# Transformer decoder block with self-attention, cross-attention mixing and a quantised feed-forward

A Trainium2 kernel in raw Bass, and a series of changes to it. Each change is traced through the code, then its result is given.

The kernel is written for five engines with explicit semaphores: sync moves data, gpsimd builds constants, splits weights and computes inverse square roots, tensor does matmuls and transposes, scalar does exponentials and copies, and vector does reductions and normalisation. Self-attention runs as a software pipeline over 64 head-and-batch steps, with cross-attention and feed-forward weight preparation placed beside its steps. A second loop over `NT` = 8 token tiles then applies the output projection of tiles 2 to 7, three layer norms, the cross-attention mix and the gated feed-forward with quantised activations. In that loop the vector engine works on tile `m` and on the feed-forward of tile `u = m - 1` in the same iteration. All PSUM use lies in one tensor `ps` of eight banks, and counts on semaphores such as `s_gate`, `s_up`, `s_sig`, `s_hid` and `s_ln` order the engines.

## The inputs

The reference program's inputs, by name, type and shape:

~~~text
x: float32 [4, 256, 256]
ctx_1024: float32 [4, 256, 128]
L0_attn_Wq: float32 [256, 2048]
L0_attn_Wk: float32 [256, 2048]
L0_attn_Wv: float32 [256, 2048]
L0_attn_Wproj: float32 [2048, 256]
L0_attn_q_rms_w: float32 [128]
L0_attn_k_rms_w: float32 [128]
L0_attn_subln_w: float32 [128]
L0_xattn_Wq: float32 [128, 128]
L0_xattn_bq: float32 [128]
L0_xattn_Wk: float32 [128, 128]
L0_xattn_bk: float32 [128]
L0_ffn_w_gate: float32 [1024, 256]
L0_ffn_w_up: float32 [1024, 256]
L0_ffn_w_down: float32 [256, 1024]
~~~

## The kernel

This version passes the check below.

~~~python
from contextlib import ExitStack
import numpy as np
import concourse.bass as bass
from concourse import mybir
F32 = mybir.dt.float32
F32R = mybir.dt.float32r
BF16 = mybir.dt.bfloat16
ALU = mybir.AluOpType
ACT = mybir.ActivationFunctionType
AX = mybir.AxisListType
P = 128
EPS = 1e-5
ROUND = 1.5 * 2.0 ** 23
BIG = 1e30
BANK = 512
def decoder_kernel(nc, x, ctx_in, wq, wk, wv, wproj, q_rms, k_rms, subln, xwq, xbq, xwk, xbk,
                   w_gate, w_up, w_down, out):
    B, T, C = x.shape
    D = q_rms.shape[0]
    H = wq.shape[1] // D
    CC = ctx_in.shape[2]
    F = w_gate.shape[0]
    TT = T // P
    KC = C // P
    FC = F // P
    NT = B * TT
    STEPS = H * B
    PAIR = 2 * B
    TRIPS = H // 2
    EARLY = -(-TT * H // 6)
    CROSS_STEP = 3
    FF_STEP = 5
    SPLITS = 3
    VW = D + 1
    S0, S1 = slice(0, P), slice(P, 3 * P)
    SLOPE0 = 2.0 ** -0.5
    assert D == P and CC == P and T == 2 * P and C == 2 * P and B == 4 and H % 2 == 0
    assert TRIPS == FC and FF_STEP + 3 == PAIR
    ctx = ExitStack()
    with ctx:
        def sb(name, shape, dt=F32):
            return ctx.enter_context(nc.sbuf_tensor(name, shape, dt))
        def sem(name):
            return ctx.enter_context(nc.semaphore(name))
        x_sb = sb("x_sb", [P, NT, C])
        xT_hi = sb("xT_hi", [P, KC, B * T], F32R)
        xT_lo = sb("xT_lo", [P, KC, B * T], F32R)
        w_raw = sb("w_raw", [P, 2, KC, 3, D])
        w_hi = sb("w_hi", [P, 2, KC * 3 * D], F32R)
        w_lo = sb("w_lo", [P, 2, KC * 3 * D], F32R)
        bias = sb("bias", [P, 2, 3 * P])
        wp = sb("wp", [P, H, C])
        yT = sb("yT", [P, STEPS, T])
        ident = sb("ident", [P, P])
        ident16 = sb("ident16", [P, P], BF16)
        ones = sb("ones", [P, P])
        minus_half = sb("minus_half", [P, TT])
        vecs = sb("vecs", [P, 7])
        bq_col, bk_col, qk_scale, sub_scale = vecs[:, 3:4], vecs[:, 4:5], vecs[:, 5:6], vecs[:, 6:7]
        sq = sb("sq", [P, TT, 2, D + 1])
        sqy = sb("sqy", [P, TT, VW])
        qk_sum, qk_rstd = sb("qk_sum", [P, TT, 2]), sb("qk_rstd", [P, TT, 2])
        y_sum, y_rstd = sb("y_sum", [P, TT]), sb("y_rstd", [P, TT])
        qk_n = sb("qk_n", [P, TT, 2, D])
        qT = sb("qT", [P, T])
        kT = sb("kT", [P, T])
        score = sb("score", [P, 3 * P])
        neg_max = sb("neg_max", [P, 2])
        prob = sb("prob", [P, 3 * P])
        pT = sb("pT", [P, 3 * P])
        v_sb = sb("v_sb", [P, B, TT, VW])
        y_n = sb("y_n", [P, TT, D])
        prep = yT[:].rearrange("p n t -> p (n t)")
        ctx_sb = prep[:, 0:NT * CC].rearrange("p (n c) -> p n c", n=NT)
        ctxT = prep[:, 1024:1024 + B * T]
        qcT = prep[:, 2048:2048 + B * T]
        kcT = prep[:, 3072:3072 + B * T]
        xw_sb = prep[:, 4096:4096 + 2 * CC].rearrange("p (a c) -> p a c", a=2)
        xwT = prep[:, 4352:4352 + 2 * CC].rearrange("p (a c) -> p a c", a=2)
        attn_sum = prep[:, 4608:4608 + NT]
        abs_w = prep[:, 5120:5120 + F]
        attn_raw = prep[:, 11264:11264 + NT * T].rearrange("p (n t) -> p n t", n=NT)
        attn = sb("attn", [P, NT, T])
        neg_xmax = sb("neg_xmax", [P, NT])
        wgT = sb("wgT", [P, KC, F], BF16)
        wuT = sb("wuT", [P, KC, F], BF16)
        wdT = sb("wdT", [P, FC, C], BF16)
        ff_raw = sb("ff_raw", [P, 3, FC * C])
        ff_round = sb("ff_round", [P, C])
        ff_q = sb("ff_q", [P, C], BF16)
        w_sum = sb("w_sum", [P, 6])
        w_total = sb("w_total", [P, 3])
        w_scale = sb("w_scale", [P, 3])
        w_inv = sb("w_inv", [P, 3])
        res = sb("res", [P, 3, C])
        stats = sb("stats", [P, 3, nc.vector.BN_STATS_DIM])
        mean_var = sb("mean_var", [P, 3, 2])
        var_eps = sb("var_eps", [P, 3])
        ln_rstd = sb("ln_rstd", [P, 3])
        x1 = sb("x1", [P, C])
        x2 = sb("x2", [P, 2, C])
        fin = sb("fin", [P, 2, C])
        x1T = sb("x1T", [P, KC, P])
        x_most, x_scale, x_inv, h_most, h_scale, h_inv, down_scale = (sb(n, [P, 1]) for n in (
            "x_most", "x_scale", "x_inv", "h_most", "h_scale", "h_inv", "down_scale"))
        gate_up_scale = sb("gate_up_scale", [P, 2])
        round_col, table = sb("round_col", [P, 1]), sb("table", [P, 1])
        x_round = sb("x_round", [P, C])
        xq = sb("xq", [P, C], BF16)
        xqT = sb("xqT", [P, KC, P], BF16)
        sig, hid, h_round = ff_raw[:, 0, 0:F], ff_raw[:, 0, F:2 * F], ff_raw[:, 1, 0:F]
        hq = sb("hq", [P, F], BF16)
        hT = sb("hT", [P, FC, P], BF16)
        ps = ctx.enter_context(nc.psum_tensor("ps", [P, 8, BANK], F32))
        ps_qT = ps[:, 2, 0:T]
        ps_kT = ps[:, 2, T:2 * T]
        ps_s = ps[:, 3, 0:3 * P]
        ps_pT = ps[:, 4, 0:3 * P]
        ps_y = ps[:, 5, 0:TT * VW].rearrange("p (t d) -> p t d", t=TT)
        ps_yT = ps[:, 6, 0:T]
        s_x = [sem("x_batch0_loaded"), sem("x_other_batches_loaded")]
        s_vec, s_ctx, s_xw, s_wp = (sem(n) for n in ("vecs_loaded", "ctx_loaded", "xw_loaded", "wp_loaded"))
        s_ff = [sem("w_gate_loaded"), sem("w_up_loaded"), sem("w_down_loaded")]
        s_wraw = [sem("w_raw_even_loaded"), sem("w_raw_odd_loaded")]
        s_const, s_split_hi, s_split, s_bias, s_vecs = (sem(n) for n in (
            "constants_set", "w_hi_split", "w_lo_split", "bias_set", "vecs_scaled"))
        s_xT, s_xhi, s_xlo = sem("x_turned"), sem("xT_hi_set"), sem("xT_lo_set")
        s_cp = [sem("ctx_queries_projected"), sem("ctx_keys_projected")]
        s_ct, s_ctc, s_qcb, s_kcb, s_en, s_xmax, s_xexp, s_attn = (sem(n) for n in (
            "ctx_turned", "ctxT_copied", "ctx_queries_biased", "ctx_keys_biased", "energies_done", "energies_max",
            "energies_exp", "cross_attention_set"))
        s_at, s_atc = sem("cross_attention_turned"), sem("cross_attention_copied")
        s_wabs_act = sem("ff_abs_summed_by_scalar")
        s_wabs, s_wsum, s_wsc, s_wr, s_wq, s_wt, s_wtc = (sem(n) for n in (
            "ff_abs_summed", "ff_abs_total", "ff_scales_set", "ff_rounded", "ff_quantised", "ff_turned", "ff_turned_copied"))
        s_qkv = [sem("qkv_tile0_done"), sem("qkv_tile1_done")]
        s_v = [sem("v_tile0_copied"), sem("v_tile1_copied")]
        s_sq = [sem("squares_tile0_done"), sem("squares_tile1_done")]
        s_ss = [sem("sums_tile0_done"), sem("sums_tile1_done")]
        s_rs = [sem("rstd_tile0_done"), sem("rstd_tile1_done")]
        s_ry = sem("y_rstd_done")
        s_qkn = [sem("qk_tile0_normed"), sem("qk_tile1_normed")]
        s_tqk, s_qkT, s_s, s_sc, s_p, s_tp, s_pT, s_y, s_sqy, s_ssy, s_yn, s_ty, s_yT = (sem(n) for n in (
            "qk_turned", "qkT_copied", "scores_done", "scores_biased", "probs_done", "probs_turned",
            "pT_copied", "y_done", "y_squared", "y_summed", "y_normed", "y_turned", "yT_copied"))
        s_mv = [sem(f"mean_var{i}_done") for i in range(3)]
        s_lnr = [sem(f"ln_rstd{i}_done") for i in range(3)]
        s_ln = [sem(f"layer_norm{i}_done") for i in range(3)]
        (s_o, s_t1, s_x1T, s_xm, s_xq, s_gus, s_tq, s_xqT, s_gate, s_up, s_sig, s_hid, s_hs, s_hr, s_hq, s_th, s_hT,
         s_dn) = (sem(n) for n in (
             "projected", "x1_turned", "x1T_copied", "cross_mixed", "x2_quantised", "gate_up_scale_set", "xq_turned",
             "xqT_copied", "gate_done", "up_done", "sigmoid_done", "hidden_done", "hidden_scale_set",
             "hidden_rounded", "hidden_quantised", "hidden_turned", "hT_copied", "down_done"))
        s_out = [sem("out_even_stored"), sem("out_odd_stored")]
        s_dve, s_pool = sem("dve_own_order"), sem("pool_own_order")
        x_d = x.rearrange("b (t p) c -> p (b t) c", p=P)
        out_d = out.rearrange("b (t p) c -> (b t) p c", p=P)
        w_d = [w.rearrange("(k p) n -> p k n", p=P) for w in (wq, wk, wv)]
        def wait(eng, semaphore, count):
            if not isinstance(count, int) or count > 0:
                eng.wait_ge(semaphore, count)
        def attention_steps(eng, step, depth):
            for j in range(PAIR):
                step(j, j // B, j, lambda k, n=j: n >= k, 0)
            with eng.Fori(1, TRIPS) as trip:
                for j in range(PAIR):
                    step(trip * PAIR + j, trip * 2 + j // B, j, lambda k: True, trip)
            for n in range(STEPS, STEPS + depth):
                step(n, n // B, n % PAIR, lambda k, n=n: n - k < STEPS, TRIPS)
        block = ctx.enter_context(nc.Block())
        @block.sync
        def _(sp):
            def load_w(h, r):
                for a in range(3):
                    sp.dma_start(w_raw[:, r, :, a, :], w_d[a][:, :, bass.ds(h * D, D)]).then_inc(s_wraw[r], 16)
            def load_ff(i):
                w = (w_gate, w_up, w_down)[i]
                sp.dma_start(ff_raw[:, i].rearrange("p (k c) -> p k c", c=w.shape[1]),
                             w.rearrange("(k p) c -> p k c", p=P)).then_inc(s_ff[i], 16)
            sp.dma_start(xw_sb[:, 0, :], xwq).then_inc(s_xw, 16)
            sp.dma_start(xw_sb[:, 1, :], xwk).then_inc(s_xw, 16)
            sp.dma_start(ctx_sb, ctx_in.rearrange("b (t p) c -> p (b t) c", p=P)).then_inc(s_ctx, 16)
            for n, (first, last) in enumerate(((0, 1), (1, B))):
                tiles = slice(TT * first, TT * last)
                sp.dma_start(x_sb[:, tiles, :], x_d[:, tiles, :]).then_inc(s_x[n], 16)
            load_w(0, 0)
            for n, v in ((3, xbq), (4, xbk), (0, q_rms), (1, k_rms), (2, subln)):
                sp.dma_start(vecs[:, n:n + 1], v.rearrange("(p a) -> p a", a=1)).then_inc(s_vec, 16)
            load_w(1, 1)
            load_ff(0)
            load_ff(1)
            load_ff(2)
            sp.dma_start(wp[:], wproj.rearrange("(h p) c -> p h c", p=P)).then_inc(s_wp, 16)
            with sp.Fori(1, TRIPS) as trip:
                for r in range(2):
                    sp.wait_ge(s_split, trip * (2 * SPLITS) + SPLITS * (r - 1))
                    load_w(trip * 2 + r, r)
            for u in range(NT):
                sp.wait_ge(s_ln[2], u + 1)
                sp.dma_start(out_d[u], fin[:, u % 2]).then_inc(s_out[u % 2], 16)
            for slot in range(2):
                sp.wait_ge(s_out[slot], 16 * NT // 2)
        @block.gpsimd
        def _(pool):
            pool.memset(ident[:], 0.0).then_inc(s_const, 1)
            pool.memset(ones[:], 1.0).then_inc(s_const, 1)
            pool.memset(minus_half[:], -0.5).then_inc(s_const, 1)
            pool.memset(round_col[:], ROUND).then_inc(s_const, 1)
            pool.wait_ge(s_const, 4)
            pool.affine_select(out=ident[:], in_=ident[:], compare_op=ALU.not_equal, fill=1.0, base=0,
                               pattern=[[-1, P]], channel_multiplier=1).then_inc(s_const, 1)
            pool.wait_ge(s_const, 5)
            pool.tensor_copy(ident16[:], ident[:]).then_inc(s_const, 1)
            pool.memset(v_sb[:, :, :, D:VW], float(np.sqrt(D * EPS))).then_inc(s_const, 1)
            pool.memset(sq[:, :, :, D:D + 1], D * EPS).then_inc(s_const, 1)
            def split(r, piece):
                cols = slice(piece * KC * D, (piece + 1) * KC * D)
                raw = w_raw[:, r].rearrange("p k a d -> p (k a d)")[:, cols]
                pool.tensor_scalar(w_hi[:, r, cols], raw, 1.0, 1.0, ALU.mult, ALU.mult).then_inc(s_split_hi, 1)
                return raw, w_lo[:, r, cols], w_hi[:, r, cols].bitcast(F32)
            def split_lo(raw, lo, hi):
                pool.tensor_tensor(lo, raw, hi, ALU.subtract).then_inc(s_split, 1)
            pool.iota(bias[:, 0, S0], pattern=[[-1, P]], base=0, channel_multiplier=1,
                      allow_small_or_imprecise_dtypes=True).then_inc(s_bias, 1)
            pool.iota(bias[:, 0, S1], pattern=[[-1, T]], base=P, channel_multiplier=1,
                      allow_small_or_imprecise_dtypes=True).then_inc(s_bias, 1)
            pool.wait_ge(s_bias, 2)
            pool.affine_select(out=bias[:, 0, S0], in_=bias[:, 0, S0], compare_op=ALU.is_ge, fill=BIG, base=0,
                               pattern=[[-1, P]], channel_multiplier=1).then_inc(s_bias, 1)
            pool.affine_select(out=bias[:, 0, S1], in_=bias[:, 0, S1], compare_op=ALU.is_ge, fill=BIG, base=P,
                               pattern=[[-1, T]], channel_multiplier=1).then_inc(s_bias, 1)
            pool.wait_ge(s_bias, 4)
            pool.tensor_scalar(bias[:, 1, :], bias[:, 0, :], SLOPE0 ** 2, 1.0, ALU.mult, ALU.mult).then_inc(s_bias, 1)
            pool.wait_ge(s_bias, 5)
            pool.tensor_scalar(bias[:, 0, :], bias[:, 0, :], SLOPE0, 1.0, ALU.mult, ALU.mult).then_inc(s_bias, 1)
            for r in range(2):
                pool.wait_ge(s_wraw[r], 48)
                for piece in range(SPLITS):
                    parts = split(r, piece)
                    pool.wait_ge(s_split_hi, r * SPLITS + piece + 1)
                    split_lo(*parts)
            def step(n, j, live, before=None):
                if before:
                    pool.wait_ge(*before)
                if live(3):
                    pool.wait_ge(s_ssy, n - 2)
                    wait(pool, s_yn, n - 3)
                    pool.tensor_tensor(y_rstd[:], y_sum[:], minus_half[:], ALU.pow).then_inc(s_ry, 1)
                if live(0):
                    for t in range(TT):
                        pool.wait_ge(s_ss[t], n + 1)
                        wait(pool, s_qkn[t], n)
                        pool.tensor_tensor(qk_rstd[:, t, :], qk_sum[:, t, :], minus_half[:], ALU.pow).then_inc(s_rs[t], 1)
            def next_head(b, r, hi_count):
                if b < SPLITS:
                    parts = split(r, b)
                    pool.wait_ge(s_split_hi, hi_count + b + 1)
                    split_lo(*parts)
                else:
                    pool.tensor_scalar(bias[:, r], bias[:, r], 0.5, 1.0, ALU.mult, ALU.mult).then_inc(s_bias, 1)
            for j in range(B):
                step(j, j, lambda k, n=j: n >= k)
            with pool.Fori(0, TRIPS - 1) as trip:
                for j in range(PAIR):
                    n, b, r = trip * PAIR + B + j, j % B, j // B
                    before = None
                    if b == 0:
                        before = s_wraw[r], trip * 48 + 96
                    if b == SPLITS:
                        before = s_sc, n - b
                    step(n, j, lambda k: True, before)
                    next_head(b, r, trip * (2 * SPLITS) + (2 + r) * SPLITS)
            for n in range(STEPS - B, STEPS + 3):
                step(n, n % PAIR, lambda k, n=n: n - k < STEPS)
            done = 0
            def rstd(i, u):
                nonlocal done
                done += 1
                pool.wait_ge(s_mv[i], u + 1)
                pool.tensor_scalar(var_eps[:, i:i + 1], mean_var[:, i, 1:2], 1.0, EPS, ALU.mult,
                                   ALU.add).then_inc(s_pool, 1)
                pool.wait_ge(s_pool, done)
                pool.tensor_tensor(ln_rstd[:, i:i + 1], var_eps[:, i:i + 1], minus_half[:, 0:1],
                                   ALU.pow).then_inc(s_lnr[i], 1)
            for m in range(NT + 1):
                if m < NT:
                    rstd(0, m)
                    rstd(1, m)
                if m > 0:
                    rstd(2, m - 1)
        @block.tensor
        def _(pe):
            pe.wait_ge(s_const, 8)
            def turn_x(b):
                pe.wait_ge(s_x[min(b, 1)], 16)
                wait(pe, s_xlo, b - 1)
                for k in range(KC):
                    for t in range(TT):
                        last = pe.transpose(ps[:, b % 2, k * T + t * P:k * T + (t + 1) * P],
                                            x_sb[:, b * TT + t, k * P:(k + 1) * P], ident[:])
                last.then_inc(s_xT, 1)
            pe.wait_ge(s_xw, 32)
            for a in range(2):
                last = pe.transpose(ps[:, 4, a * P:(a + 1) * P], xw_sb[:, a, :], ident[:])
            last.then_inc(s_ct, 1)
            pe.wait_ge(s_ctx, 16)
            for g in range(2):
                for i in range(4):
                    last = pe.transpose(ps[:, 5 + g, i * P:(i + 1) * P], ctx_sb[:, 4 * g + i, :], ident[:])
                last.then_inc(s_ct, 1)
            turn_x(0)
            turn_x(1)
            for a, banks in enumerate(((7, 4), (2, 3))):
                for g, bank in enumerate(banks):
                    pe.wait_ge(s_ctc, g + 2)
                    pe.matmul(ps[:, bank, :], xwT[:, a, :], ctxT[:, g * BANK:(g + 1) * BANK],
                              start=True, stop=True).then_inc(s_cp[a], 1)
            turn_x(2)
            turn_x(3)
            pe.wait_ge(s_qcb, 2)
            pe.wait_ge(s_kcb, 2)
            for b in range(B):
                for t in range(TT):
                    last = pe.matmul(ps[:, 4 + b, t * T:(t + 1) * T], qcT[:, b * T + t * P:b * T + (t + 1) * P],
                                     kcT[:, b * T:(b + 1) * T], start=True, stop=True)
                last.then_inc(s_en, 1)
            pe.wait_ge(s_xlo, B)
            def project(u, heads):
                b, t = u // TT, u % TT
                for h in heads:
                    if h == 0:
                        if u < 2:
                            pe.wait_ge(s_wp, 16)
                            pe.wait_ge(s_qkn[u], STEPS)
                        else:
                            pe.wait_ge(s_mv[0], u - 1)
                    if h in (0, H - 1):
                        pe.wait_ge(s_yT, h * B + b + 1)
                    last = pe.matmul(ps[:, u % 2, 0:C], yT[:, h * B + b, t * P:(t + 1) * P], wp[:, h, :],
                                     start=(h == 0), stop=(h == H - 1))
                    if h == H - 1:
                        last.then_inc(s_o, 1)
            def project_early(part):
                for i in range(part * EARLY, min((part + 1) * EARLY, TT * H)):
                    project(i // H, [i % H])
            def beside(n):
                if n == 2:
                    pe.wait_ge(s_xexp, NT)
                if n == 3:
                    pe.wait_ge(s_wabs, 3)
                    pe.wait_ge(s_wabs_act, 3)
                    pe.matmul(ps[:, 7, 0:6], ones[:], w_sum[:], start=True, stop=True).then_inc(s_wsum, 1)
            def turn_cross(b):
                pe.wait_ge(s_attn, b + 1)
                pe.wait_ge(s_wsc, 1)
                wait(pe, s_wtc, b + CROSS_STEP + 1 - FF_STEP)
                for k in range(TT):
                    for t in range(TT):
                        last = pe.transpose(ps[:, 7, k * T + t * P:k * T + (t + 1) * P],
                                            attn_raw[:, b * TT + t, k * P:(k + 1) * P], ident[:])
                last.then_inc(s_at, 1)
            def turn_ff(n, i, trip):
                unit = trip * 3 + i
                if isinstance(n, int):
                    pe.wait_ge(s_atc, n - CROSS_STEP)
                wait(pe, s_wtc, unit)
                pe.wait_ge(s_wq, unit + 1)
                turned = ps[:, 7, 0:P].bitcast(BF16)
                for k in range(2):
                    last = pe.transpose(turned[:, k * P:(k + 1) * P], ff_q[:, k * P:(k + 1) * P], ident16[:])
                last.then_inc(s_wt, 1)
            def step(n, head, j, live, trip):
                b, r = j % B, j // B
                if isinstance(n, int):
                    beside(n)
                def qkv(t):
                    if not live(0):
                        project_early((n - STEPS) * TT + t)
                        return
                    if b == 0 and t == 0:
                        pe.wait_ge(s_split, head * SPLITS + SPLITS)
                    wait(pe, s_qkn[t], n)
                    tok = slice(b * T + t * P, b * T + (t + 1) * P)
                    parts = [(xa, wa, k) for k in range(KC) for xa, wa in
                             ((xT_hi, w_hi), (xT_hi, w_lo), (xT_lo, w_hi))]
                    for i, (xa, wa, k) in enumerate(parts):
                        last = pe.matmul(ps[:, t, 0:3 * D], xa[:, k, tok], wa[:, r, k * 3 * D:(k + 1) * 3 * D],
                                         start=(i == 0), stop=(i == len(parts) - 1))
                    last.then_inc(s_qkv[t], 1)
                qkv(0)
                if live(1):
                    for t in range(TT):
                        pe.wait_ge(s_qkn[t], n)
                    wait(pe, s_qkT, n - 1)
                    for a, dst in enumerate((ps_qT, ps_kT)):
                        for t in range(TT):
                            last = pe.transpose(dst[:, t * P:(t + 1) * P], qk_n[:, t, a, :], ident[:])
                    last.then_inc(s_tqk, 1)
                if live(2):
                    pe.wait_ge(s_p, n - 1)
                    wait(pe, s_pT, n - 2)
                    for i in range(3):
                        last = pe.transpose(ps_pT[:, i * P:(i + 1) * P], prob[:, i * P:(i + 1) * P], ident[:])
                    last.then_inc(s_tp, 1)
                qkv(1)
                if live(1):
                    pe.wait_ge(s_qkT, n)
                    wait(pe, s_sc, n - 1)
                    pe.matmul(ps_s[:, S0], qT[:, 0:P], kT[:, 0:P], start=True, stop=True)
                    pe.matmul(ps_s[:, S1], qT[:, P:T], kT[:], start=True, stop=True).then_inc(s_s, 1)
                if live(2):
                    pe.wait_ge(s_pT, n - 1)
                    if live(3):
                        pe.wait_ge(s_yn, n - 2)
                    v = v_sb[:, (j - 2) % B]
                    pe.matmul(ps_y[:, 0, :], pT[:, 0:P], v[:, 0, :], start=True, stop=True)
                    pe.matmul(ps_y[:, 1, :], pT[:, P:2 * P], v[:, 0, :], start=True, stop=False)
                    pe.matmul(ps_y[:, 1, :], pT[:, 2 * P:3 * P], v[:, 1, :], start=False, stop=True).then_inc(s_y, 1)
                if live(0) and j >= FF_STEP:
                    turn_ff(n, j - FF_STEP, trip)
                if live(3):
                    pe.wait_ge(s_yn, n - 2)
                    wait(pe, s_yT, n - 3)
                    for t in range(TT):
                        last = pe.transpose(ps_yT[:, t * P:(t + 1) * P], y_n[:, t, :], ident[:])
                    last.then_inc(s_ty, 1)
                if isinstance(n, int) and CROSS_STEP <= n < CROSS_STEP + B:
                    turn_cross(n - CROSS_STEP)
            attention_steps(pe, step, 3)
            fills = (4, 2, 5, 2, 1)
            later = [(u, h) for u in range(TT, NT) for h in range(H)]
            assert sum(fills) * (NT - 1) >= len(later)
            turned = ps[:, 2, :].bitcast(BF16)
            for m in range(NT + 1):
                u = m - 1
                def fill(i):
                    for _ in range(min(fills[i], len(later))):
                        tile, head = later.pop(0)
                        project(tile, [head])
                fill(0)
                if m < NT:
                    b, t = m // TT, m % TT
                    pe.wait_ge(s_ln[0], m + 1)
                    if m == 0:
                        pe.wait_ge(s_yT, STEPS)
                    for k in range(KC):
                        last = pe.transpose(ps[:, 2, k * P:(k + 1) * P], x1[:, k * P:(k + 1) * P], ident[:])
                    last.then_inc(s_t1, 1)
                fill(1)
                if m < NT:
                    pe.wait_ge(s_x1T, m + 1)
                    wait(pe, s_mv[2], m - 1)
                    for k in range(KC):
                        last = pe.matmul(ps[:, 3, 0:T], x1T[:, k, :], attn[:, b * TT + k, :],
                                         start=(k == 0), stop=(k == KC - 1))
                    last.then_inc(s_xm, 1)
                fill(2)
                if m > 0:
                    pe.wait_ge(s_hq, u + 1)
                    for f in range(FC):
                        last = pe.transpose(turned[:, f * P:(f + 1) * P], hq[:, f * P:(f + 1) * P], ident16[:])
                    last.then_inc(s_th, 1)
                fill(3)
                if m > 0:
                    pe.wait_ge(s_hT, u + 1)
                    if m < NT:
                        pe.wait_ge(s_mv[1], m + 1)
                    for f in range(FC):
                        last = pe.matmul(ps[:, 3, 0:C], hT[:, f, :], wdT[:, f, :], start=(f == 0), stop=(f == FC - 1))
                    last.then_inc(s_dn, 1)
                if m < NT:
                    pe.wait_ge(s_xq, m + 1)
                    for k in range(KC):
                        last = pe.transpose(turned[:, k * P:(k + 1) * P], xq[:, k * P:(k + 1) * P], ident16[:])
                    last.then_inc(s_tq, 1)
                fill(4)
                if m < NT:
                    pe.wait_ge(s_xqT, m + 1)
                    pe.wait_ge(s_wtc, 3 * FC)
                    wait(pe, s_hid, m)
                    for i, (w, done) in enumerate(((wgT, s_gate), (wuT, s_up))):
                        for f in range(2):
                            for k in range(KC):
                                last = pe.matmul(ps[:, 4 + 2 * i + f, :], xqT[:, k, :], w[:, k, f * BANK:(f + 1) * BANK],
                                                 start=(k == 0), stop=(k == KC - 1))
                        last.then_inc(done, 1)
        @block.scalar
        def _(act):
            def x_hi(b):
                act.wait_ge(s_xT, b + 1)
                act.copy(xT_hi[:, :, b * T:(b + 1) * T],
                         ps[:, b % 2, :].rearrange("p (k t) -> p k t", k=KC)).then_inc(s_xhi, 1)
            act.wait_ge(s_ct, 1)
            act.copy(xwT.rearrange("p a c -> p (a c)"), ps[:, 4, 0:2 * P]).then_inc(s_ctc, 1)
            for g in range(2):
                act.wait_ge(s_ct, g + 2)
                act.copy(ctxT[:, g * BANK:(g + 1) * BANK], ps[:, 5 + g, :]).then_inc(s_ctc, 1)
            x_hi(0)
            x_hi(1)
            act.wait_ge(s_vec, 80)
            for g in range(2):
                act.wait_ge(s_cp[1], g + 1)
                act.activation(kcT[:, g * BANK:(g + 1) * BANK], ps[:, 2 + g, :], ACT.Identity,
                               bias=bk_col).then_inc(s_kcb, 1)
            x_hi(2)
            x_hi(3)
            def exponentials(b):
                act.wait_ge(s_xmax, b + 1)
                for t in range(TT):
                    i = b * TT + t
                    act.activation(attn_raw[:, i, :], ps[:, 4 + b, t * T:(t + 1) * T], ACT.Exp, bias=neg_xmax[:, i:i + 1],
                                   accum_out=attn_sum[:, i:i + 1]).then_inc(s_xexp, 1)
            def sum_ff(half):
                act.wait_ge(s_ff[half // 2], 16)
                act.activation(abs_w, ff_raw[:, half // 2, half % 2 * F:(half % 2 + 1) * F], ACT.Abs,
                               accum_out=w_sum[:, half:half + 1]).then_inc(s_wabs_act, 1)
            exponentials(0)
            exponentials(1)
            def step(n, head, j, live, trip):
                def squares(t):
                    act.wait_ge(s_qkv[t], n + 1)
                    wait(act, s_ss[t], n)
                    act.activation(sq[:, t, :, 0:D], ps[:, t, 0:2 * D].rearrange("p (a d) -> p a d", a=2),
                                   ACT.Square).then_inc(s_sq[t], 1)
                    if live(4) and t == 0:
                        act.wait_ge(s_y, n - 3)
                    act.copy(v_sb[:, j % B, t, 0:D], ps[:, t, 2 * D:3 * D]).then_inc(s_v[t], 1)
                if live(2):
                    act.wait_ge(s_sc, n - 1)
                    wait(act, s_tp, n - 2)
                    act.activation(prob[:, S0], score[:, S0], ACT.Exp, bias=neg_max[:, 0:1], scale=-1.0)
                    act.activation(prob[:, S1], score[:, S1], ACT.Exp, bias=neg_max[:, 1:2], scale=-1.0).then_inc(s_p, 1)
                if isinstance(n, int) and n == STEPS + 2:
                    act.activation(table[:], round_col[:], ACT.Sigmoid)
                if live(4):
                    act.wait_ge(s_ty, n - 3)
                    act.activation(yT[:, n - 4, :], ps_yT, ACT.Copy, scale=sub_scale).then_inc(s_yT, 1)
                if isinstance(n, int) and CROSS_STEP < n <= CROSS_STEP + B:
                    b = n - CROSS_STEP - 1
                    act.wait_ge(s_at, b + 1)
                    act.copy(attn[:, TT * b:TT * (b + 1), :].rearrange("p n t -> p (n t)"), ps[:, 7, :]).then_inc(s_atc, 1)
                if live(0):
                    squares(0)
                if live(1):
                    act.wait_ge(s_tqk, n)
                    wait(act, s_s, n - 1)
                    act.activation(qT[:], ps_qT, ACT.Copy, scale=qk_scale)
                    act.copy(kT[:], ps_kT).then_inc(s_qkT, 1)
                if live(0):
                    squares(1)
                if isinstance(n, int) and n < 2:
                    exponentials(n + 2)
                if isinstance(n, int) and n < 3:
                    wait(act, s_wabs_act, n)
                    sum_ff(n + 3)
                if live(2):
                    act.wait_ge(s_y, n - 1)
                    wait(act, s_ssy, n - 2)
                    act.activation(sqy[:], ps_y, ACT.Square).then_inc(s_sqy, 1)
                if live(0) and j >= FF_STEP:
                    i = j - FF_STEP
                    act.wait_ge(s_wt, trip * 3 + i + 1)
                    turned = ps[:, 7, 0:P].bitcast(BF16)
                    if i < 2:
                        act.copy((wgT, wuT)[i][:, :, bass.ds(trip * P, P)],
                                 turned.rearrange("p (k f) -> p k f", k=KC)).then_inc(s_wtc, 1)
                    else:
                        act.copy(wdT[:, bass.ds(trip, 1), :].rearrange("p a c -> p (a c)"), turned).then_inc(s_wtc, 1)
            attention_steps(act, step, 4)
            for m in range(NT + 1):
                u = m - 1
                if m < NT:
                    act.wait_ge(s_t1, m + 1)
                    act.copy(x1T[:].rearrange("p k t -> p (k t)"), ps[:, 2, 0:C]).then_inc(s_x1T, 1)
                if m > 0:
                    act.wait_ge(s_hs, u + 1)
                    wait(act, s_hq, u)
                    act.activation(h_round, hid, ACT.Identity, scale=h_inv[:], bias=round_col[:]).then_inc(s_hr, 1)
                    act.wait_ge(s_th, u + 1)
                    act.copy(hT[:].rearrange("p f t -> p (f t)"), ps[:, 2, :].bitcast(BF16)).then_inc(s_hT, 1)
                if m < NT:
                    act.wait_ge(s_tq, m + 1)
                    act.copy(xqT[:].rearrange("p k t -> p (k t)"), ps[:, 2, 0:P].bitcast(BF16)).then_inc(s_xqT, 1)
                    act.wait_ge(s_gate, m + 1)
                    act.wait_ge(s_gus, m + 1)
                    act.activation(sig, ps[:, 4:6, :].rearrange("p a f -> p (a f)"), ACT.Sigmoid,
                                   scale=gate_up_scale[:, 0:1]).then_inc(s_sig, 1)
        @block.vector
        def _(dve):
            chain = [0]
            def link(ins):
                chain[0] += 1
                ins.then_inc(s_dve, 1)
                dve.wait_ge(s_dve, chain[0])
            def x_lo(b):
                dve.wait_ge(s_xhi, b + 1)
                tok = slice(b * T, (b + 1) * T)
                dve.tensor_tensor(xT_lo[:, :, tok], ps[:, b % 2, :].rearrange("p (k t) -> p k t", k=KC),
                                  xT_hi[:, :, tok].bitcast(F32), ALU.subtract).then_inc(s_xlo, 1)
            def sum_ff(half):
                dve.wait_ge(s_ff[half // 2], 16)
                cols = slice(half % 2 * F, (half % 2 + 1) * F)
                dve.tensor_reduce(w_sum[:, half:half + 1], ff_raw[:, half // 2, cols], AX.X, ALU.add,
                                  apply_absolute_value=True).then_inc(s_wabs, 1)
            x_lo(0)
            x_lo(1)
            dve.wait_ge(s_vec, 80)
            for g, bank in enumerate((7, 4)):
                dve.wait_ge(s_cp[0], g + 1)
                dve.tensor_scalar(qcT[:, g * BANK:(g + 1) * BANK], ps[:, bank, :], bq_col, None,
                                  ALU.add).then_inc(s_qcb, 1)
            x_lo(2)
            x_lo(3)
            dve.tensor_scalar(sub_scale, vecs[:, 2:3], float(D) ** 0.5, None, ALU.mult).then_inc(s_vecs, 1)
            dve.tensor_tensor(qk_scale, vecs[:, 0:1], vecs[:, 1:2], ALU.mult).then_inc(s_vecs, 1)
            dve.wait_ge(s_vecs, 2)
            dve.tensor_scalar(qk_scale, qk_scale, -float(D) ** 0.5, None, ALU.mult).then_inc(s_vecs, 1)
            for b in range(B):
                dve.wait_ge(s_en, b + 1)
                dve.tensor_reduce(neg_xmax[:, TT * b:TT * (b + 1)], ps[:, 4 + b, :].rearrange("p (t m) -> p t m", t=TT),
                                  AX.X, ALU.max, negate=True).then_inc(s_xmax, 1)
            sum_ff(0)
            def ff_scales():
                dve.wait_ge(s_wsum, 1)
                link(dve.tensor_reduce(w_total[:], ps[:, 7, 0:6].rearrange("p (w h) -> p w h", h=2), AX.X, ALU.add))
                link(dve.tensor_scalar(w_scale[:], w_total[:], 1.0 / (F * C), EPS, ALU.mult, ALU.add))
                dve.reciprocal(w_inv[:], w_scale[:]).then_inc(s_wsc, 1)
            def norm_cross(b):
                if b == 0:
                    dve.wait_ge(s_xexp, NT)
                    link(dve.reciprocal(attn_sum, attn_sum))
                batch = attn_raw[:, TT * b:TT * (b + 1), :]
                total = attn_sum[:, TT * b:TT * (b + 1)].unsqueeze(2).to_broadcast([P, TT, T])
                dve.tensor_tensor(batch, batch, total, ALU.mult).then_inc(s_attn, 1)
            def quantise_ff(i, trip):
                unit = trip * 3 + i
                if i < 2:
                    raw = ff_raw[:, i, bass.ds(trip * C, C)].rearrange("p (k f) -> p k f", k=2)
                else:
                    raw = ff_raw[:, i].rearrange("p (o f) -> p o f", o=2)[:, :, bass.ds(trip * P, P)]
                rounded = ff_round[:].rearrange("p (k f) -> p k f", k=2)
                wait(dve, s_wq, unit)
                dve.wait_ge(s_wsc, 1)
                dve.tensor_scalar(rounded, raw, w_inv[:, i:i + 1], ROUND, ALU.mult, ALU.add).then_inc(s_wr, 1)
                dve.wait_ge(s_wr, unit * 2 + 1)
                dve.tensor_scalar(ff_round[:], ff_round[:], -ROUND, 1.0, ALU.add, ALU.min).then_inc(s_wr, 1)
                wait(dve, s_wt, unit)
                dve.wait_ge(s_wr, unit * 2 + 2)
                dve.tensor_scalar(ff_q[:], ff_round[:], -1.0, None, ALU.max).then_inc(s_wq, 1)
            def step(n, head, j, live, trip):
                def norm(t, m):
                    dve.wait_ge(s_rs[t], m + 1)
                    dve.wait_ge(s_v[t], m + 1)
                    wait(dve, s_tqk, m)
                    r = qk_rstd[:, t, :].unsqueeze(2).to_broadcast([P, 2, D])
                    dve.tensor_tensor(qk_n[:, t], ps[:, t, 0:2 * D].rearrange("p (a d) -> p a d", a=2), r,
                                      ALU.mult).then_inc(s_qkn[t], 1)
                def sums(t):
                    dve.wait_ge(s_sq[t], n + 1)
                    wait(dve, s_rs[t], n)
                    dve.tensor_reduce(qk_sum[:, t, :], sq[:, t], AX.X, ALU.add).then_inc(s_ss[t], 1)
                if live(1):
                    norm(1, n - 1)
                if live(3):
                    dve.wait_ge(s_sqy, n - 2)
                    wait(dve, s_ry, n - 3)
                    dve.tensor_reduce(y_sum[:], sqy[:], AX.X, ALU.add).then_inc(s_ssy, 1)
                if live(0) and j >= FF_STEP:
                    quantise_ff(j - FF_STEP, trip)
                if live(0):
                    sums(0)
                if live(3):
                    dve.wait_ge(s_ry, n - 2)
                    wait(dve, s_ty, n - 3)
                    dve.tensor_tensor(y_n[:], ps_y[:, :, 0:D], y_rstd[:].unsqueeze(2).to_broadcast([P, TT, D]),
                                      ALU.mult).then_inc(s_yn, 1)
                if live(2):
                    dve.wait_ge(s_tp, n - 1)
                    wait(dve, s_y, n - 2)
                    dve.tensor_copy(pT[:], ps_pT).then_inc(s_pT, 1)
                if live(0):
                    norm(0, n)
                if isinstance(n, int):
                    if n == CROSS_STEP:
                        ff_scales()
                    if CROSS_STEP <= n < CROSS_STEP + B:
                        norm_cross(n - CROSS_STEP)
                if j % B == 1 and not isinstance(n, int):
                    dve.wait_ge(s_bias, head + 5)
                if live(0):
                    sums(1)
                if live(1):
                    dve.wait_ge(s_bias, 6)
                    dve.wait_ge(s_s, n)
                    wait(dve, s_p, n - 1)
                    r = ((j - 1) // B) % 2
                    for t, s in enumerate((S0, S1)):
                        last = dve.tensor_tensor_reduce(score[:, s], ps_s[:, s], bias[:, r, s], 1.0, 3e38, ALU.add,
                                                        ALU.min, neg_max[:, t:t + 1])
                    last.then_inc(s_sc, 1)
                if isinstance(n, int) and n < 2:
                    sum_ff(n + 1)
            attention_steps(dve, step, 3)
            def moments(i):
                link(dve.bn_stats(stats[:, i], res[:, i]))
                dve.bn_aggr(mean_var[:, i], stats[:, i]).then_inc(s_mv[i], 1)
            def normed(i, m, dst):
                dve.wait_ge(s_lnr[i], m + 1)
                dve.tensor_scalar(dst, res[:, i], mean_var[:, i, 0:1], ln_rstd[:, i:i + 1], ALU.subtract,
                                  ALU.mult).then_inc(s_ln[i], 1)
                dve.wait_ge(s_ln[i], m + 1)
            def act_scale(most, scale, inverse):
                link(dve.tensor_scalar(scale, most, EPS, 1.0 / 127.0, ALU.max, ALU.mult))
                return dve.reciprocal(inverse, scale)
            def finish(u):
                wait(dve, s_out[u % 2], 16 * (u // 2))
                normed(2, u, fin[:, u % 2])
            for m in range(NT + 1):
                u = m - 1
                if m < NT:
                    dve.wait_ge(s_o, m + 1)
                    link(dve.tensor_tensor(res[:, 0], ps[:, m % 2, 0:C], x_sb[:, m, :], ALU.add))
                    moments(0)
                if m > 1:
                    finish(u - 1)
                if m > 0:
                    dve.wait_ge(s_up, u + 1)
                    dve.wait_ge(s_sig, u + 1)
                    dve.scalar_tensor_tensor(out=hid, in0=ps[:, 6:8, :].rearrange("p a f -> p (a f)"),
                                             scalar=gate_up_scale[:, 1:2], in1=sig, op0=ALU.mult,
                                             op1=ALU.mult).then_inc(s_hid, 1)
                if m < NT:
                    normed(0, m, x1[:])
                if m > 0:
                    dve.wait_ge(s_hid, u + 1)
                    link(dve.tensor_reduce(h_most[:], hid, AX.X, ALU.max, apply_absolute_value=True))
                    act_scale(h_most[:], h_scale[:], h_inv[:]).then_inc(s_hs, 1)
                    dve.tensor_scalar(down_scale[:], h_scale[:], w_scale[:, 2:3], None, ALU.mult)
                if m < NT:
                    dve.wait_ge(s_xm, m + 1)
                    link(dve.tensor_tensor(res[:, 1], ps[:, 3, 0:T], x1[:], ALU.add))
                    moments(1)
                if m > 0:
                    dve.wait_ge(s_hr, u + 1)
                    dve.tensor_scalar(hq[:], h_round, ROUND + 127.0, -ROUND, ALU.min, ALU.add).then_inc(s_hq, 1)
                if m < NT:
                    normed(1, m, x2[:, m % 2])
                    link(dve.tensor_reduce(x_most[:], x2[:, m % 2], AX.X, ALU.max, apply_absolute_value=True))
                    link(act_scale(x_most[:], x_scale[:], x_inv[:]))
                    link(dve.tensor_scalar(x_round[:], x2[:, m % 2], x_inv[:], ROUND, ALU.mult, ALU.add))
                    dve.tensor_scalar(xq[:], x_round[:], ROUND + 127.0, -ROUND, ALU.min, ALU.add).then_inc(s_xq, 1)
                    dve.tensor_scalar(gate_up_scale[:], w_scale[:, 0:2], x_scale[:], None, ALU.mult).then_inc(s_gus, 1)
                if m > 0:
                    dve.wait_ge(s_dn, u + 1)
                    wait(dve, s_ln[2], u)
                    link(dve.scalar_tensor_tensor(out=res[:, 2], in0=ps[:, 3, 0:C], scalar=down_scale[:],
                                                  in1=x2[:, u % 2], op0=ALU.mult, op1=ALU.add))
                    moments(2)
            finish(NT - 1)
_INS = ["x", "ctx_1024", "L0_attn_Wq", "L0_attn_Wk", "L0_attn_Wv", "L0_attn_Wproj", "L0_attn_q_rms_w",
        "L0_attn_k_rms_w", "L0_attn_subln_w", "L0_xattn_Wq", "L0_xattn_bq", "L0_xattn_Wk", "L0_xattn_bk",
        "L0_ffn_w_gate", "L0_ffn_w_up", "L0_ffn_w_down"]
def kernel(**inputs):
    import concourse.bacc as bacc
    from concourse.bass_utils import run_bass_kernel_spmd
    nc = bacc.Bacc("TRN2", target_bir_lowering=False, num_devices=1)
    arrays, args = {}, []
    for name in _INS:
        a = np.ascontiguousarray(inputs[name])
        arrays[f"in_{name}"] = a
        args.append(nc.dram_tensor(f"in_{name}", a.shape, mybir.dt.from_np(a.dtype), kind="ExternalInput").ap())
    args.append(nc.dram_tensor("out_0", inputs["x"].shape, F32, kind="ExternalOutput").ap())
    decoder_kernel(nc, *args)
    r = run_bass_kernel_spmd(nc, [arrays], core_ids=[0])
    return r.results[0]["out_0"]
~~~

## The check

Each version is built for the chip and then run in the instruction-level simulator with its race detector on. The run must end, and the outputs must be finite and agree with the reference within bounds. A version can fail by a data race (a PSUM bank conflict among them), a semaphore race, a deadlock, NaN or inf, wrong values, a read of memory that it has not written, or a refusal by the build. The simulator fills memory that was never written with NaN and refuses most reads of bytes that still belong to an earlier tile.

## Change 1, to the kernel above

~~~diff
--- before.py
+++ after.py
@@ -477,13 +477,13 @@
                 if m < NT:
                     pe.wait_ge(s_xqT, m + 1)
                     pe.wait_ge(s_wtc, 3 * FC)
-                    wait(pe, s_hid, m)
+                    wait(pe, s_hid, 2 * m)
                     for i, (w, done) in enumerate(((wgT, s_gate), (wuT, s_up))):
                         for f in range(2):
                             for k in range(KC):
                                 last = pe.matmul(ps[:, 4 + 2 * i + f, :], xqT[:, k, :], w[:, k, f * BANK:(f + 1) * BANK],
                                                  start=(k == 0), stop=(k == KC - 1))
-                        last.then_inc(done, 1)
+                            last.then_inc(done, 1)
         @block.scalar
         def _(act):
             def x_hi(b):
@@ -581,10 +581,11 @@
                 if m < NT:
                     act.wait_ge(s_tq, m + 1)
                     act.copy(xqT[:].rearrange("p k t -> p (k t)"), ps[:, 2, 0:P].bitcast(BF16)).then_inc(s_xqT, 1)
-                    act.wait_ge(s_gate, m + 1)
                     act.wait_ge(s_gus, m + 1)
-                    act.activation(sig, ps[:, 4:6, :].rearrange("p a f -> p (a f)"), ACT.Sigmoid,
-                                   scale=gate_up_scale[:, 0:1]).then_inc(s_sig, 1)
+                    for f in range(2):
+                        act.wait_ge(s_gate, 2 * m + f + 1)
+                        act.activation(sig[:, f * BANK:(f + 1) * BANK], ps[:, 4 + f, :], ACT.Sigmoid,
+                                       scale=gate_up_scale[:, 0:1]).then_inc(s_sig, 1)
         @block.vector
         def _(dve):
             chain = [0]
@@ -712,6 +713,12 @@
             def act_scale(most, scale, inverse):
                 link(dve.tensor_scalar(scale, most, EPS, 1.0 / 127.0, ALU.max, ALU.mult))
                 return dve.reciprocal(inverse, scale)
+            def hidden(u, f):
+                half = slice(f * BANK, (f + 1) * BANK)
+                dve.wait_ge(s_up, 2 * u + f + 1)
+                dve.wait_ge(s_sig, 2 * u + f + 1)
+                dve.scalar_tensor_tensor(out=hid[:, half], in0=ps[:, 6 + f, :], scalar=gate_up_scale[:, 1:2],
+                                         in1=sig[:, half], op0=ALU.mult, op1=ALU.mult).then_inc(s_hid, 1)
             def finish(u):
                 wait(dve, s_out[u % 2], 16 * (u // 2))
                 normed(2, u, fin[:, u % 2])
@@ -732,10 +739,14 @@
                 if m < NT:
                     normed(0, m, x1[:])
                 if m > 0:
-                    dve.wait_ge(s_hid, u + 1)
+                    hidden(u, 1)
+                if m > 0:
+                    dve.wait_ge(s_hid, 2 * (u + 1))
                     link(dve.tensor_reduce(h_most[:], hid, AX.X, ALU.max, apply_absolute_value=True))
                     act_scale(h_most[:], h_scale[:], h_inv[:]).then_inc(s_hs, 1)
                     dve.tensor_scalar(down_scale[:], h_scale[:], w_scale[:, 2:3], None, ALU.mult)
+                if m > 1:
+                    finish(u - 1)
                 if m < NT:
                     dve.wait_ge(s_xm, m + 1)
                     link(dve.tensor_tensor(res[:, 1], ps[:, 3, 0:T], x1[:], ALU.add))
~~~

The change signals `s_gate`, `s_up` and `s_sig` per half, doubles the tensor engine's `s_hid` count, and adds calls of `hidden(u, 1)` and `finish(u - 1)` beside the existing code. Two things are to be checked: whether the full-width `scalar_tensor_tensor` waits for both halves of `sig` and `ps[:, 6:8, :]`, and whether `s_ln[2]` reaches `u + 1` only once `fin[:, u % 2]` holds tile `u`.

Tile 0 raises `s_up` to 1 after bank 6 and to 2 after bank 7, and the two sigmoids raise `s_sig` to 1 and then 2. The full-width `scalar_tensor_tensor` is still in the loop behind `dve.wait_ge(s_up, u + 1)` and `dve.wait_ge(s_sig, u + 1)`. At `m = 1`, `u = 0`, both ask for 1. Its `in0` is `ps[:, 6:8, :]`, so the vector engine reads bank 7 while the tensor engine may still be writing it. The earlier wait for `s_o` at 2 concerns projections issued before this loop and orders nothing here. The same instruction reads the second half of `sig` without its increment.

`s_ln[2]` has a second fault. From `m = 2`, `finish(u - 1)` is called twice, so tile 0 alone raises the count to 2. The sync engine's wait for tile 1 then passes before `fin[:, 1]` is written. The bank 7 read comes first, because it stands at `m = 1`, where `if m > 1` admits no `finish`.

Verdict: it fails with a data race.

Result: the version failed with a data race.

~~~text
PsumBankConflict: PSUM bank conflict (core 0): DVE READ(ps) and the earlier PE WRITE(ps) both use PSUM bank 7, partitions 0-31, and nothing orders them: the earlier instruction is PE instruction #1827 and engine DVE is only synchronized with PE instructions through #1825. Two engines may not access one 2048-byte PSUM bank within the same 32-partition quadrant at the same time, reads included and whether or not their bytes overlap (here partitions 0-127 on PE and 0-127 on DVE): the bank is one single-ported RAM per partition and the hardware does not arbitrate. On trn2 the NEFF runs to completion and NRT reports TRAINIUM_NC_ERROR_TYPE_PSUM_COLLISION (NRT_EXEC_COMPLETED_WITH_ERR, code 1004), a colliding read can return corrupted data and a colliding Activation or DVE write is mostly dropped; measured for every pairing of a PE write, an Activation read or write and a DVE read or write in one block, clean across quadrants and across banks. Order the two with a semaphore wait, or put them on different banks. (neuron-cc's scheduler fences such pairs, in a pass concourse does not run; Tile serializes the accesses to each PSUM bank.)
[cut]
~~~

## Change 2, to the kernel above

~~~diff
--- before.py
+++ after.py
@@ -483,7 +483,7 @@
                             for k in range(KC):
                                 last = pe.matmul(ps[:, 4 + 2 * i + f, :], xqT[:, k, :], w[:, k, f * BANK:(f + 1) * BANK],
                                                  start=(k == 0), stop=(k == KC - 1))
-                        last.then_inc(done, 1)
+                            last.then_inc(done, 1)
         @block.scalar
         def _(act):
             def x_hi(b):
@@ -581,10 +581,11 @@
                 if m < NT:
                     act.wait_ge(s_tq, m + 1)
                     act.copy(xqT[:].rearrange("p k t -> p (k t)"), ps[:, 2, 0:P].bitcast(BF16)).then_inc(s_xqT, 1)
-                    act.wait_ge(s_gate, m + 1)
                     act.wait_ge(s_gus, m + 1)
-                    act.activation(sig, ps[:, 4:6, :].rearrange("p a f -> p (a f)"), ACT.Sigmoid,
-                                   scale=gate_up_scale[:, 0:1]).then_inc(s_sig, 1)
+                    for f in range(2):
+                        act.wait_ge(s_gate, 2 * m + f + 1)
+                        act.activation(sig[:, f * BANK:(f + 1) * BANK], ps[:, 4 + f, :], ACT.Sigmoid,
+                                       scale=gate_up_scale[:, 0:1]).then_inc(s_sig, 1)
         @block.vector
         def _(dve):
             chain = [0]
@@ -712,6 +713,12 @@
             def act_scale(most, scale, inverse):
                 link(dve.tensor_scalar(scale, most, EPS, 1.0 / 127.0, ALU.max, ALU.mult))
                 return dve.reciprocal(inverse, scale)
+            def hidden(u, f):
+                half = slice(f * BANK, (f + 1) * BANK)
+                dve.wait_ge(s_up, 2 * u + f + 1)
+                dve.wait_ge(s_sig, 2 * u + f + 1)
+                dve.scalar_tensor_tensor(out=hid[:, half], in0=ps[:, 6 + f, :], scalar=gate_up_scale[:, 1:2],
+                                         in1=sig[:, half], op0=ALU.mult, op1=ALU.mult).then_inc(s_hid, 1)
             def finish(u):
                 wait(dve, s_out[u % 2], 16 * (u // 2))
                 normed(2, u, fin[:, u % 2])
@@ -721,21 +728,19 @@
                     dve.wait_ge(s_o, m + 1)
                     link(dve.tensor_tensor(res[:, 0], ps[:, m % 2, 0:C], x_sb[:, m, :], ALU.add))
                     moments(0)
-                if m > 1:
-                    finish(u - 1)
-                if m > 0:
-                    dve.wait_ge(s_up, u + 1)
-                    dve.wait_ge(s_sig, u + 1)
-                    dve.scalar_tensor_tensor(out=hid, in0=ps[:, 6:8, :].rearrange("p a f -> p (a f)"),
-                                             scalar=gate_up_scale[:, 1:2], in1=sig, op0=ALU.mult,
-                                             op1=ALU.mult).then_inc(s_hid, 1)
+                if m > 0:
+                    hidden(u, 0)
                 if m < NT:
                     normed(0, m, x1[:])
                 if m > 0:
-                    dve.wait_ge(s_hid, u + 1)
+                    hidden(u, 1)
+                if m > 0:
+                    dve.wait_ge(s_hid, 2 * (u + 1))
                     link(dve.tensor_reduce(h_most[:], hid, AX.X, ALU.max, apply_absolute_value=True))
                     act_scale(h_most[:], h_scale[:], h_inv[:]).then_inc(s_hs, 1)
                     dve.tensor_scalar(down_scale[:], h_scale[:], w_scale[:, 2:3], None, ALU.mult)
+                if m > 1:
+                    finish(u - 1)
                 if m < NT:
                     dve.wait_ge(s_xm, m + 1)
                     link(dve.tensor_tensor(res[:, 1], ps[:, 3, 0:T], x1[:], ALU.add))
~~~

The change computes the sigmoid and gating product in halves, with `s_gate`, `s_up`, `s_sig` and `s_hid` raised per half, and moves `finish(u - 1)` later. Two things are to be checked: whether `finish(u - 1)` reads `res[:, 2]` and `mean_var` before the next tile replaces them, and whether `wait(pe, s_hid, m)` holds back the gate and up matmuls until the previous tile's halves are consumed.

In iteration `m`, `finish(u - 1)` reads `res[:, 2]` and `mean_var[:, 2]`, left by the tail of the previous iteration, and raises `s_ln[2]` to `u`. Tile `u` replaces `res[:, 2]` only at the tail, behind `wait(dve, s_ln[2], u)`, and `moments(2)` follows. Gpsimd renews `ln_rstd[:, 2:3]` for tile `u` only after that. The later position still reads the right tile.

`s_hid` now rises twice per tile, so at `m = 1` the count 1 in `wait(pe, s_hid, m)` stands only for `hidden(0, 0)`. Earlier in the same iteration, however, the tensor engine passes `pe.wait_ge(s_xq, m + 1)`. The vector engine raises that count only after `dve.wait_ge(s_hid, 2 * (u + 1))`, which is `2 * m`. Both halves of tile `u` are then consumed, and `hidden(u, 1)` waited for both sigmoids, so banks 4 to 7 are free.

The Trainium skill's page "TensorE: Matmul & The Clock Gate" states that matmuls complete in program order, so `2 * u + f + 1` on `s_up` means bank `6 + f` of tile `u`; `s_gate` is matched likewise.

Verdict: it passes the check.

Result: the version passed the check.

## Change 3, on top of change 2

~~~diff
--- before.py
+++ after.py
@@ -477,7 +477,7 @@
                 if m < NT:
                     pe.wait_ge(s_xqT, m + 1)
                     pe.wait_ge(s_wtc, 3 * FC)
-                    wait(pe, s_hid, m)
+                    wait(pe, s_hid, 2 * m)
                     for i, (w, done) in enumerate(((wgT, s_gate), (wuT, s_up))):
                         for f in range(2):
                             for k in range(KC):
~~~

The change raises the tensor engine's wait before the gate and up matmuls from `m` to `2 * m` on `s_hid`. Two things are to be checked: whether `s_hid` at `2 * m` means that both `hidden` calls of every earlier tile have finished with `sig` and banks 6 and 7, and whether the vector engine can reach that count without work the tensor engine issues after the wait.

Each `hidden` call raises `s_hid` once, so tiles 0 to `m - 1` give exactly `2 * m`. A call for tile `m` cannot add to that count early, because it waits for `s_up` at `2 * m + 1`, which only the matmuls behind this wait raise. The increment is attached to the product that reads bank `6 + f` and its half of `sig`. `hidden(u, 1)` also waits for `s_sig` at `2 * u + 2`, so both sigmoids have read banks 4 and 5. The count therefore stands for all four banks being free.

The calls for tile `m - 1` need `s_up` and `s_sig` up to `2 * m`; their matmuls were issued in iteration `m - 1`. Before the changed line, iteration `m` also passes `pe.wait_ge(s_xq, m + 1)`. The vector engine raises that only after `dve.wait_ge(s_hid, 2 * (u + 1))` with `u + 1 = m`, so the count is already present. At `m = 0` the helper `wait` emits nothing, and at `m = 7` it asks for 14. No circle can form.

Verdict: it passes the check.

Result: the version passed the check.
